# A change to a kernel

A Trainium2 kernel in raw Bass. Each change is traced through the code before it is run; then its result is given, and at the end why.

## The inputs

From the reference program:

~~~python
kernel_name = 'mk_sandwich_d2_jaxref_r8_1cc07a'
~~~

The reference program's inputs, by name, type and shape:

~~~text
L0_attn_hidden_states: float32 [4, 512, 512]
L0_attn_Wq: float32 [512, 512]
L0_attn_Wkv: float32 [512, 32]
L0_attn_Wo: float32 [512, 512]
L0_ffn_q_scales: float32 [512, 16]
L0_ffn_q_vals: int32 [512, 16, 32]
L0_ffn_bias: float32 [512]
L1_attn_Wq: float32 [4096, 512]
L1_attn_Wkr: float32 [512, 512]
L1_attn_Wdk: float32 [512, 512]
L1_attn_Wupk: float32 [512, 512]
L1_attn_Wupv: float32 [1024, 512]
L1_attn_Wo: float32 [512, 4096]
L1_ffn_w_gate: float32 [8, 170, 64]
L1_ffn_w_up: float32 [8, 170, 64]
L1_ffn_w_down: float32 [8, 64, 170]
~~~

## The kernel

This version passes the check below. Parts that the changes do not touch are left out, as marked.

~~~python
from contextlib import ExitStack
import concourse.bass as bass
import numpy as np
from concourse import mybir
ALU = mybir.AluOpType
ACT = mybir.ActivationFunctionType
AX = mybir.AxisListType
F32 = mybir.dt.float32
F16 = mybir.dt.float16
I32 = mybir.dt.int32
RMAX = bass.bass_isa.ReduceOp.max
RADD = bass.bass_isa.ReduceOp.add
P = 128
B, S, D = 4, 512, 512
KT = D // P
TT = S // P
# ... lines 17 to 29 left out
HG = H1 // G1
UP = 64 + E1
WK = E1 + E1
HID = 1360
HT = -(-HID // P)
OH, OD = HID // 8, D // 8
# ... lines 36 to 39 left out
class Chain:
    def __init__(self, eng, sem):
        self.eng, self.sem, self.n = eng, sem, 0
    def tick(self, ins):
        ins.then_inc(self.sem, 1)
        self.n += 1
    def settle(self):
        self.eng.wait_ge(self.sem, self.n)
# ... lines 48 to 63 left out
    def sem(self, name):
        s = self.stack.enter_context(self.nc.semaphore(name))
        self.sems.append(s)
        return s
def split_matrices(nc, sc, tag, jobs, gm, rg, before={}, after={}, middle={}):
# ... lines 69 to 80 left out
    with nc.Block() as block:
        @block.sync
        def _(sp):
            before.get("sync", nothing)(sp)
            for i, job in enumerate(jobs):
                for dst, src in job[1]:
                    sp.dma_start(dst, src).then_inc(s_ld[i], 16)
# ... lines 88 to 98 left out
        def _(dve):
            before.get("vector", nothing)(dve)
            ch = Chain(dve, s_dv)
            for i, job in enumerate(jobs):
                raw = flat(job[2])
# ... lines 104 to 113 left out
            for i, job in enumerate(jobs):
# ... lines 115 to 120 left out
                dve.scalar_tensor_tensor(flat(job[4]), flat(job[2]), rg[:, i:i + 1], flat(job[3]),
                                         ALU.mult, ALU.subtract).then_inc(s_lo, 1)
# ... lines 123 to 130 left out
def layer0(nc, A, W0, C, K0, xT, x2_dram):
    with ExitStack() as stack:
        sc = Scope(nc, stack)
# ... lines 134 to 140 left out
        xf, aT, sl, row = K0.xf, K0.aT, K0.sl, K0.row
# ... lines 142 to 145 left out
        on = sc.sb("heads_normed", [P, TT, D])
# ... lines 147 to 171 left out
        st = sc.sb("st", [P, 2, TT, 6])
# ... lines 173 to 187 left out
        s_ad = sc.sem("s_rows_added")
# ... lines 189 to 279 left out
        filled, emptied, counted = {}, {}, {}
# ... lines 281 to 318 left out
        with nc.Block() as block:
            @block.sync
            def _(sp):
                def stack_queries(g):
                    sp.wait_ge(s_qd, g + 1)
                    if g >= GP:
                        sp.wait_ge(*filled[("x", GP * (g - GP) + 3, 4)])
# ... lines 326 to 339 left out
                for n in STEPS:
# ... lines 341 to 358 left out
                    if b is not None and b < LAST:
                        sp.wait_ge(s_ad, TT * (add_no["a2", b] + 1))
# ... lines 361 to 366 left out
            def _(pool):
# ... lines 368 to 379 left out
                def norm_heads(p):
                    b = p // PAIRS
                    pool.wait_ge(s_ro, p + 1)
                    if p % GP == 0 and b >= 1:
                        pool.wait_ge(*filled[("o", b - 1, p % PAIRS // GP)])
# ... lines 385 to 392 left out
                def weights_hi(p):
# ... lines 394 to 399 left out
                    pool.tensor_tensor(ph[1][:, p % 2, 4, :], px[:, p % 2, 4, :], ph[0][:, p % 2, 4, :],
                                       ALU.subtract).then_inc(s_wc, 1)
                def add_rows(u, tiles):
# ... lines 403 to 405 left out
                    for t in tiles:
                        pool.wait_ge(s_nm, TT * norm_no[u] + t + 1)
                        y = ya if kind == "a1" else yb
                        pool.tensor_tensor(xb[:, t, :], xb[:, t, :], y[:, t, :], ALU.add).then_inc(s_ad, 1)
# ... lines 410 to 429 left out
            def _(pe):
# ... lines 431 to 511 left out
                def half(u, i):
# ... lines 513 to 525 left out
                    if i:
                        ins.then_inc(filled[u][0], 1)
# ... lines 528 to 584 left out
            def _(act):
# ... lines 586 to 593 left out
                def hi4(u):
                    act.wait_ge(*filled[u])
                    kind, b, t = u
                    if t == 0 and kind == "n1":
                        act.wait_ge(*filled[("q", GP * (b - 1) + 3)])
# ... lines 599 to 604 left out
                def evacuate(u):
# ... lines 606 to 608 left out
                    elif kind == "K":
                        act.wait_ge(*filled[u])
# ... lines 611 to 613 left out
                    elif kind == "V":
                        act.wait_ge(*filled[u])
                        if b >= 2:
                            act.wait_ge(*filled[("pv", PAIRS * (b - 1) - 1)])
# ... lines 618 to 620 left out
                    elif kind == "q":
                        g = u[1]
                        act.wait_ge(*filled[u])
# ... lines 624 to 627 left out
                    elif kind == "y":
                        act.wait_ge(*filled[u])
# ... lines 630 to 633 left out
                def normalise(u):
                    kind, b = u
                    src = {"n1": xf, "a1": ya, "a2": yb, "n2": xb, "n3": xb}[kind]
                    dst = {"n1": xf, "a1": ya, "n2": ya, "a2": yb, "n3": yb}[kind]
                    act.wait_ge(s_rs, norm_no[u] + 1)
                    if kind in ("n2", "n3"):
                        act.wait_ge(s_ad, TT * (add_no["a" + str(int(kind[1]) - 1), b] + 1))
                    for t in range(TT):
                        act.activation(dst[:, t, :], src[:, t, :], ACT.Identity, scale=rs[:, t:t + 1],
                                       bias=nb[:, t:t + 1]).then_inc(s_nm, 1)
                def exponential(p, i):
                    if p >= 2 and i in (0, 2, 4):
                        act.wait_ge(*((s_wl, 2 * (p - 2) + 1), (s_wl, 2 * (p - 2) + 2), (s_wc, p - 1))[i // 2])
                    act.wait_ge(*filled[("x", p, i)])
                    act.activation(px[:, p % 2, i, :], bank_of(("x", p, i))[:, :], ACT.Exp,
                                   scale=unit[:, 0:1]).then_inc(s_ed, 1)
                def copy_heads(p):
                    act.wait_ge(*filled[("pv", p)])
# ... lines 652 to 655 left out
                def maxima_hi(g):
                    act.wait_ge(*filled[("m", g)])
# ... lines 658 to 661 left out
                def stack_keys(b):
                    for i, k in enumerate((kz, ks)):
                        act.wait_ge(s_kb, 2 * b + i + 1)
                        if b >= 2:
                            act.wait_ge(*filled[("x", PAIRS * (b - 1) - 1, 4)])
                        for e, half in enumerate(("even", "odd")):
                            act.activation(k[:, b % 2, e, :], kb[:, i, :], ACT.Copy,
                                           scale=row[half][:, 0:1]).then_inc(s_kr, 1)
# ... lines 670 to 691 left out
                for k, t in tail_rows:
                    src, dst = ((ya, ya), (xb, ya), (yb, yb), (xb, yb))[k]
# ... lines 694 to 701 left out
            def _(dve):
# ... lines 703 to 728 left out
                def statistics(t, src):
                    ch.tick(dve.bn_stats(st[:, int(src is xf), t, :], src[:, t, :]))
# ... lines 731 to 738 left out
                def lo4(u):
                    dve.wait_ge(s_th, filled[u][1])
                    dve.tensor_tensor(transposed(u, 1), bank_of(u)[:, :].rearrange("p (k c) -> p k c", c=P),
                                      transposed(u, 0), ALU.subtract).then_inc(s_tl, 1)
                def stack_keys(u):
                    b = u[1]
                    dve.wait_ge(s_kh, b + 1)
                    dve.tensor_tensor(kk[1][:, :], bank_of(u)[:, :], kk[0][:, :], ALU.subtract).then_inc(s_kd, 1)
# ... lines 747 to 754 left out
                    dve.tensor_scalar(kb[:, 1, :], kb[:, 0, :], row["max"][:, 0:1], None, ALU.add).then_inc(s_kb, 1)
                def evacuate(u):
# ... lines 757 to 761 left out
                    elif kind == "V":
                        dve.wait_ge(s_vh, b + 1)
                        dve.tensor_tensor(v2[:, b % 2, :, EV:EV + E0],
                                          bank_of(u)[:, 0:TT * E0].rearrange("p (t e) -> p t e", e=E0),
                                          v2[:, b % 2, :, 0:E0], ALU.subtract).then_inc(s_vd, 1)
                    elif kind == "q":
                        dve.wait_ge(s_qh, b + 1)
                        dve.scalar_tensor_tensor(qq[1][:, b % 2, :], bank_of(u)[:, :], fq[:, 0:1], qq[0][:, b % 2, :],
                                                 ALU.mult, ALU.subtract).then_inc(s_qd, 1)
# ... lines 771 to 773 left out
                    elif kind == "f":
                        dve.wait_ge(*filled[u])
# ... lines 776 to 781 left out
                def maximise(p, which):
                    g, pp = p // GP, p % GP
                    if g >= 2 and pp == 0:
                        dve.wait_ge(*filled[("m", g - 2)])
                    m4 = mx[:, g % 2, 0:32].rearrange("p (e a t) -> p e a t", e=2, t=TT)
                    for i in which:
                        bank = bank_of(("s", p, i))
                        dve.wait_ge(*filled[("s", p, i)])
# ... lines 790 to 798 left out
                def weights_lo(p, i):
# ... lines 800 to 803 left out
                    dve.tensor_tensor(ph[1][:, p % 2, c, :], px[:, p % 2, c, :], ph[0][:, p % 2, c, :],
                                      ALU.subtract).then_inc(s_wl, 1)
# ... lines 806 to 811 left out
                def maxima_lo(g):
                    dve.wait_ge(s_mh, g + 1)
                    dve.scalar_tensor_tensor(mh[1][:, g % 2, :], bank_of(("m", g))[0:32, 0:P], -1.0 / MAXU,
                                             mh[0][:, g % 2, :], ALU.mult, ALU.subtract).then_inc(s_md, 1)
# ... lines 816 to 821 left out
                for n in STEPS:
# ... lines 823 to 841 left out
                    for u in norms_at(n):
# ... lines 843 to 845 left out
                        for t in range(TT):
                            if kind == "n1":
                                statistics(t, xf)
                            elif kind in ("n2", "n3"):
                                dve.wait_ge(s_ad, TT * add_no["a" + str(int(kind[1]) - 1), b] + t + 1)
# ... lines 851 to 883 left out
class FirstRows:
# ... lines 885 to 893 left out
        self.row = {n: keep.sb(f"row_{n}", [P, 1]) for n in ("hi", "lo", "pos", "max", "even", "odd")}
# ... lines 895 to 898 left out
        self.st = sc.sb("first_st", [P, TT, 6])
# ... lines 900 to 914 left out
        self.ch = None
# ... lines 916 to 931 left out
    def statistics(self, dve):
        ch = self.ch = Chain(dve, self.s_dv)
        dve.wait_ge(self.s_x, 16)
        for t in range(TT):
            ch.tick(dve.bn_stats(self.st[:, t, :], self.xf[:, t, :]))
        ch.settle()
        for t in range(TT):
            ch.tick(dve.bn_aggr(self.mv[:, t, :], self.st[:, t, :]))
        ch.settle()
        dve.tensor_scalar(self.ve[:, :], self.mv[:, :, 1], EPS, None, ALU.add).then_inc(self.s_ve, 1)
    def normalise(self, act):
        act.wait_ge(self.s_rs, 1)
        for t in range(TT):
            act.activation(self.xf[:, t, :], self.xf[:, t, :], ACT.Identity, scale=self.rs[:, t:t + 1],
                           bias=self.nb[:, t:t + 1]).then_inc(self.s_nm, 1)
# ... lines 947 to 960 left out
    def low(self, dve, banks):
        for t in range(TT):
            dve.wait_ge(self.s_hi, t + 1)
            dve.tensor_tensor(self.aT[1][:, :, t * P:(t + 1) * P], banks[t][:, :].rearrange("p (k c) -> p k c", c=P),
                              self.aT[0][:, :, t * P:(t + 1) * P], ALU.subtract).then_inc(self.s_lo, 1)
    def constants(self, dve):
        ch, row, ident = self.ch, self.row, self.C["ident"]
# ... lines 968 to 992 left out
class FusedUpProjections:
# ... lines 994 to 999 left out
        self.bank = [sc.ps(f"fu_bank{i}", [P, S]) for i in range(8)]
# ... lines 1001 to 1004 left out
        self.tiles = [(m, n) for n in range(self.NU // S) for m in range(KT)]
    def load(self, sp, part):
        if part == 0:
            sp.dma_start(self.wd[:, :, :], self.A["wdk1"].rearrange("(k p) n -> p k n", p=P)).then_inc(self.s_ld[0], 16)
        else:
            c = slice((part - 1) * S, part * S)
            sp.dma_start(self.wu[:, :, c], self.A["wup1"][:, c].rearrange("(k p) n -> p k n", p=P)).then_inc(
                self.s_ld[part], 16)
    def bank_of(self, i):
        return self.bank[(i if i < 4 else i + 4) % 8]
    def multiply(self, pe, rows):
        pe.wait_ge(self.s_ld[0], 16)
        for i, (m, n) in enumerate(self.tiles):
            pe.wait_ge(self.s_ld[n + 1], 16)
            if i == 4:
                rows.transpose(pe, self.bank[4:8])
# ... lines 1021 to 1032 left out
    def store(self, sp):
        for i, (m, n) in enumerate(self.tiles):
            sp.wait_ge(self.s_e, i + 1)
            sp.dma_start(self.dram[m * P:(m + 1) * P, n * S:(n + 1) * S], self.fused[:, i, :]).then_inc(self.s_o, 16)
        sp.wait_ge(self.s_o, 16 * len(self.tiles))
class FeedForwardStart:
    def __init__(self, keep, A, C):
        self.A, self.C = A, C
        self.raw_kv = keep.sb("raw_kv", [P, KT, WK])
        self.up = keep.sb("tern_compact_up", [P, 8, OH], F16)
        self.scale = keep.sb("tern_scale", [P, 3])
        self.half = keep.sb("half", [P, 3])
        self.nhalf = keep.sb("nhalf", [P, 3])
# ... lines 1046 to 1048 left out
        n = OH * D // P
        self.gate = spare[:, 0:n].bitcast(F16).rearrange("p (c o) -> p c o", c=8)
        self.compact = (self.gate, self.up[:, :, :])
        self.st = spare[:, n:n + 6 * TT].rearrange("p (t s) -> p t s", s=6)
# ... lines 1053 to 1056 left out
    def prepare(self, sc, raw_q, raw_o, xT, yacc, x2_dram):
        def flat(ap):
            return ap[:, :, :].rearrange("p a b -> p (a b)")
        n = 8 * OH
        self.raw = [flat(raw_q)[:, 0:n], flat(raw_o)[:, 0:n], flat(self.raw_kv)[:, 0:OH * D // P]]
        self.above = [flat(raw_q)[:, n:n + n // 2], flat(raw_o)[:, n:n + n // 2]]
# ... lines 1063 to 1068 left out
        self.s_cp = sc.sem("s2_compact_ternary")
# ... lines 1070 to 1072 left out
        self.s_nd = sc.sem("s2_ready_to_add")
        self.s_ad = sc.sem("s2_x_added")
        self.s_xn = sc.sem("s2_normed_rows")
# ... lines 1076 to 1078 left out
        self.ch = None
    def row(self, t):
        return self.yacc[:, t, :]
    def on_sync(self, sp, i, free):
        if i == 2:
            free("q")
            for h in range(2):
                sp.dma_start(self.raw[0][h * 64:(h + 1) * 64, :], self.A["w_gate"]).then_inc(self.s_ld[0], 16)
            free("kv")
            sp.dma_start(self.raw[2], self.A["w_down_once"]).then_inc(self.s_ld[2], 16)
        if i == 7:
# ... lines 1090 to 1096 stand in the diff
        if i == 9:
            for k in range(3):
# ... lines 1099 to 1111 stand in the diff
        if self.ch is None:
            self.ch = Chain(dve, self.s_dv)
        ch, scale = self.ch, self.scale
        GATE, UPW, DOWN = range(3)
        def abs_sum(k, loads):
# ... lines 1117 to 1154 stand in the diff
            ch.settle()
            ch.tick(dve.tensor_scalar(self.half[:, :], scale[:, :], 0.5, None, ALU.mult))
            ch.tick(dve.tensor_scalar(self.nhalf[:, :], scale[:, :], -0.5, None, ALU.mult))
            ch.tick(dve.tensor_scalar(self.kup[:, :], scale[:, GATE:GATE + 1], 16.0, TINY, ALU.mult, ALU.max))
            ch.settle()
            ch.tick(dve.tensor_tensor(self.cdn[:, :], self.kup[:, :], scale[:, UPW:UPW + 1], ALU.mult))
# ... lines 1161 to 1177 stand in the diff
            ins = pe.transpose(out[:, k * P:(k + 1) * P], self.nb[:, t, k * P:(k + 1) * P], self.C["ident"][:, :])
        ins.then_inc(self.s_tf, 1)
    def high(self, act, t, bank):
        act.wait_ge(self.s_tf, t + 1)
        act.activation(self.xT[0][:, :, t * P:(t + 1) * P], bank[:, :].rearrange("p (k c) -> p k c", c=P),
                       ACT.Copy).then_inc(self.s_th, 1)
    def low(self, dve, t, bank):
        dve.wait_ge(self.s_th, t + 1)
        dve.tensor_tensor(self.xT[1][:, :, t * P:(t + 1) * P], bank[:, :].rearrange("p (k c) -> p k c", c=P),
                          self.xT[0][:, :, t * P:(t + 1) * P], ALU.subtract).then_inc(self.s_tl, 1)
def attention1(nc, A, C, F, xT, yacc, x2_dram, fused_dram):
    with ExitStack() as stack:
        sc = Scope(nc, stack)
        NB = B * G1
        NH = NB * HG
# ... lines 1193 to 1215 left out
        pr = [sc.sb("probs_hi", [P, 2, TRIW], F16), sc.sb("probs_lo", [P, 2, TRIW], F16)]
# ... lines 1217 to 1221 left out
        bank = [sc.ps(f"bank1_{i}", [P, S]) for i in range(8)]
# ... lines 1223 to 1273 left out
        STEPS = range(NH + WO_LAG + 1)
        def projected(n):
            out = [("k", 0)] if n == 0 else []
            if 0 <= n < NH:
                out.append(("q", n))
                if n % HG == 1:
                    out.append(("v", n // HG))
                if n % HG == 3 and n // HG + 1 < NB:
                    out.append(("k", n // HG + 1))
            return out
# ... lines 1284 to 1290 stand in the diff
            if 0 <= n - 2 < NH:
                fillings += [("s", n - 2, i) for i in range(3)]
            if 0 <= n - PV_LAG < NH:
                fillings.append(("pv", n - PV_LAG))
            if 0 <= n - WO_LAG < NH:
                fillings.append(("wo", n - WO_LAG))
            fillings += turned(n)
        place = {u: i for i, u in enumerate(fillings)}
# ... lines 1299 to 1312 left out
        def bank_of(u):
            return bank[place[u] % 8]
# ... lines 1315 to 1328 left out
        for n in STEPS:
            for m in maxima.get(n, []):
                max_no[m] = len(max_no)
            for p in pieces.get(n, []):
                piece_no[p] = len(piece_no)
        def piece(p):
# ... lines 1335 to 1337 left out
            if kind == "q":
                c = slice(h * P, (h + 1) * P)
                return wq[0][:, :, c], wq[1][:, :, c], raw_q[:, :, c], GQ
            c = slice(0, P) if kind == "k" else slice(P, WK)
            return wkv[0][:, :, c], wkv[1][:, :, c], raw_kv[:, :, c], GKV
        with nc.Block() as block:
            @block.sync
            def _(sp):
                def transpose(m):
                    for a, done in ((0, s_ph), (1, s_pl)):
                        sp.wait_ge(done, m + 1)
# ... lines 1349 to 1354 left out
                for n in STEPS:
                    g, i = n // PG, n % PG
                    if i == 1 and g + 1 < G1:
                        if g >= 1:
                            sp.wait_ge(s_wl, piece_no["v", g, 0] + 1)
                        for dst, src in load_kv(g + 1):
                            sp.dma_start(dst, src).then_inc(s_lkv, 16)
# ... lines 1362 to 1470 left out
            def _(act):
# ... lines 1472 to 1479 left out
                def roped_hi(u):
                    i = rope_no[u]
                    act.wait_ge(s_qf, i + 1)
                    if u[0] == "k":
                        if u[1] >= 2:
                            act.wait_ge(s_sf, 3 * HG * (u[1] - 1))
                        dst = kT[0][:, u[1] % 2, :]
                    else:
                        if u[1] >= 3:
                            act.wait_ge(s_sf, 3 * (u[1] - 2))
                        dst = qT[0][:, u[1] % 3, :]
                    act.activation(dst, qf[:, i % 2, :], ACT.Copy).then_inc(s_qh, 1)
# ... lines 1492 to 1518 left out
                def weights_hi(p):
                    kind, g, h = p
                    hi, _, raw, i = piece(p)
# ... lines 1522 to 1529 left out
                    act.activation(hi, raw, ACT.Copy, scale=rg[:, i:i + 1]).then_inc(s_wh, 1)
# ... lines 1531 to 1549 left out
            def _(dve):
                ch = Chain(dve, s_dv)
                def probs_lo(m):
                    dve.wait_ge(s_ph, m + 1)
                    for t in range(TT):
                        c = slice(TRI[t], TRI[t] + P * (t + 1))
                        ins = dve.scalar_tensor_tensor(pr[1][:, m % 2, c], xp[:, m % 3, c], rl[:, m % 3, t:t + 1],
                                                       pr[0][:, m % 2, c], ALU.mult, ALU.subtract)
                    ins.then_inc(s_pl, 1)
                def roped_lo(u):
# ... lines 1560 to 1562 left out
                    dve.tensor_tensor(lo, qf[:, i % 2, :], hi, ALU.subtract).then_inc(s_ql, 1)
# ... lines 1564 to 1570 left out
                def values_lo(u):
                    dve.wait_ge(s_vh, u[1] + 1)
                    dve.tensor_tensor(flat(v[1][:, u[1] % 2, :, :]), bank_of(u)[:, :],
                                      flat(v[0][:, u[1] % 2, :, :]), ALU.subtract).then_inc(s_rd, 1)
                def masked_scores(m):
                    for i, tiles in enumerate(TILES):
                        col = 0
                        dve.wait_ge(s_sf, 3 * m + i + 1)
                        for t in tiles:
# ... lines 1580 to 1599 left out
                def outputs_lo(m):
                    bg, h = m // HG, m % HG
                    dve.wait_ge(s_oh, m + 1)
                    dve.tensor_tensor(oT[1][:, bg % 2, :, h, :],
                                      bank_of(("pv", m))[:, :].rearrange("p (t c) -> p t c", c=P),
                                      oT[0][:, bg % 2, :, h, :], ALU.subtract).then_inc(s_od, 1)
                def row_max(m):
                    i, g = m
                    sem, count, raw = ((s_lkv, 5 * 16 * g, raw_kv), (s_lq, 16 * g, raw_q),
                                       (s_lo, 16 * (g + 1), raw_o))[i]
                    dve.wait_ge(sem, count)
                    dve.tensor_reduce(am[:, i:i + 1], flat(raw[:, :, :]), AX.X, ALU.max,
                                      apply_absolute_value=True).then_inc(s_am, 1)
                def reciprocal(m):
                    i, g = m
                    dve.wait_ge(s_gm, max_no[m] + 1)
                    ch.tick(dve.tensor_scalar(gm[:, i:i + 1], gm[:, i:i + 1], TINY, None, ALU.max))
                    ch.settle()
                    dve.reciprocal(rg[:, i:i + 1], gm[:, i:i + 1]).then_inc(s_rg, 1)
                    dve.wait_ge(s_rg, max_no[m] + 1)
                    if i == GO:
                        ch.tick(dve.tensor_scalar(cy[:, g % 2:g % 2 + 1], gm[:, GKV:GKV + 1], gm[:, GO:GO + 1],
                                                  None, ALU.mult))
                        ch.settle()
                    if i == GQ:
                        score_scale(g)
                def score_scale(g):
                    ch.tick(dve.tensor_scalar(cs[:, g % 2:g % 2 + 1], gm[:, GQ:GQ + 1], gm[:, GKV:GKV + 1],
                                              -E1 ** -0.5, ALU.mult, ALU.mult))
                    ch.settle()
                def weights_lo(p):
                    hi, lo, raw, i = piece(p)
                    dve.wait_ge(s_wh, piece_no[p] + 1)
# ... lines 1633 to 1640 stand in the diff
                        add_projection(n - 1 - WO_LAG)
                    for u in projected(n):
                        if u[0] == "v":
                            values_lo(u)
                        else:
# ... lines 1646 to 1651 stand in the diff
                    for p in pieces.get(n, []):
                        weights_lo(p)
                    for m in maxima.get(n, []):
                        row_max(m)
                    for m in inverted.get(n, []):
# ... lines 1657 to 1662 left out
def feed_forward1(nc, A, C, F, xT, yacc, x2_dram, out):
    with ExitStack() as stack:
        sc = Scope(nc, stack)
        tg = sc.sb("tern_gate", [P, KT, HID], F16)
        tu = sc.sb("tern_up", [P, KT, HID], F16)
        td = sc.sb("tern_down", [P, HT, D], F16)
        raw_down = sc.sb("raw_down", [P, HT, D])
        above = sc.sb("above_half", [P, D], F16)
# ... lines 1671 to 1677 left out
        st = sc.sb("st3", [P, 2, TT, 6])
# ... lines 1679 to 1681 left out
        bank_g = [sc.ps(f"bank_g{i}", [P, S]) for i in range(2)]
        bank_u = [sc.ps(f"bank_u{i}", [P, S]) for i in range(2)]
# ... lines 1684 to 1688 left out
        LAST = B - 1
        s_sg = sc.sem("s3_signs_loaded")
        s_dl = sc.sem("s3_down_loaded")
        s_x = sc.sem("s3_x_loaded")
# ... lines 1693 to 1698 stand in the diff
        s_rs = sc.sem("s3_rstd")
        s_nd = sc.sem("s3_ready_to_add")
        s_ad = sc.sem("s3_x_added")
        s_yn = sc.sem("s3_y_normed")
        s_xn = sc.sem("s3_normed_rows")
# ... lines 1704 to 1706 left out
        s_gf = sc.sem("s3_gate_filled")
        s_uf = sc.sem("s3_up_filled")
# ... lines 1709 to 1711 left out
        s_hl = sc.sem("s3_hidden_lo")
        s_yf = sc.sem("s3_y_filled")
        s_yd = sc.sem("s3_y_out")
        s_fin = sc.sem("s3_final")
# ... lines 1716 to 1729 stand in the diff
        norms = []
        for b in range(B):
            if b >= 1:
                norms.append(("y", b - 1))
            if b < LAST:
                norms += [("a", b + 1), ("n", b + 1)]
        norm_no = {u: i for i, u in enumerate(norms)}
        with nc.Block() as block:
            @block.sync
            def _(sp):
# ... lines 1740 to 1746 left out
                for b in range(B):
# ... lines 1748 to 1750 left out
                    if b + 1 < LAST:
                        sp.wait_ge(s_ad, TT * (b + 1))
# ... lines 1753 to 1755 left out
                    sp.dma_start(out[LAST, t * P:(t + 1) * P, :], yb[:, t, :]).then_inc(s_out, 16)
                sp.wait_ge(s_out, 16 * (LAST + TT))
            @block.gpsimd
            def _(pool):
# ... lines 1760 to 1767 stand in the diff
                    pool.tensor_tensor(x, x, sgn[0:w, k, :].unsqueeze(2).to_broadcast([w, 8, OD]),
                                       ALU.mult).then_inc(s_td, 1)
                for b in range(B):
                    if b >= 1:
                        rstd(("y", b - 1))
                        for t in range(TT):
                            pool.wait_ge(s_yn, TT * (b - 1) + t + 1)
                            pool.tensor_tensor(yb[:, t, :], row(b - 1, t), yb[:, t, :], ALU.add).then_inc(s_fin, 1)
                    if b < LAST:
                        rstd(("a", b + 1))
                        pool.wait_ge(s_x, 16 * (b + 1))
                        for t in range(TT):
                            pool.wait_ge(s_nd, TT * b + t + 1)
                            pool.tensor_tensor(row(b + 1, t), xb[:, t, :], nb[:, t, :], ALU.add).then_inc(s_ad, 1)
# ... lines 1782 to 1786 left out
            def _(pe):
                def transpose(b, t):
                    n = (b - 1) * TT + t
                    pe.wait_ge(s_xn, n + 1)
                    if n >= 2:
                        pe.wait_ge(s_tl, n - 1)
                    for k in range(KT):
                        ins = pe.transpose(bank_t[n % 2][:, k * P:(k + 1) * P], nb[:, t, k * P:(k + 1) * P],
                                           C["ident"][:, :])
# ... lines 1796 to 1806 stand in the diff
                            for c in range(2):
                                ins = pe.matmul(bank[i % 2][0:w, :], tern[:, k, m * P:m * P + w],
                                                xT[c][:, k, b * S:(b + 1) * S], start=(k == 0 and c == 0),
                                                stop=(k == KT - 1 and c == 1))
                        ins.then_inc(filled, 1)
                def down(b, t):
# ... lines 1813 to 1815 left out
                    for m in range(HT):
                        w = width(m)
                        if t == 0:
                            if b == 0:
                                pe.wait_ge(s_td, m + 1)
# ... lines 1821 to 1836 left out
            def _(act):
                def block_copy(eng, dst, src, s):
                    eng.activation(dst, src, ACT.Copy, scale=s).then_inc(s_ea, 1)
                def silu(b, m):
                    i, w = b * HT + m, width(m)
                    act.wait_ge(s_gf, i + 1)
                    if i >= 2:
                        act.wait_ge(s_hf, i - 1)
                    act.activation(sl[0:w, i % 2, :], bank_g[i % 2][0:w, :], ACT.Silu,
# ... lines 1846 to 1855 left out
                for c in range(2):
                    expand(act, c, ACT_UNITS, block_copy)
                for b in range(B):
                    for m in range(HT + 1):
# ... lines 1860 to 1863 left out
                        if b == 0 and m + 2 < 8:
                            expand(act, m + 2, ACT_UNITS, block_copy)
# ... lines 1866 to 1869 left out
            def _(dve):
                ch = Chain(dve, s_dv)
                def block_copy(eng, dst, src, s):
                    eng.tensor_scalar(dst, src, s, None, ALU.mult).then_inc(s_ev, 1)
                def ternary_down(k):
# ... lines 1875 to 1878 left out
                    ch.tick(dve.tensor_scalar(above[0:w, :], raw_down[0:w, k, :], F.half[0:w, DOWN:DOWN + 1], None,
                                              ALU.is_gt))
                    ch.settle()
                    dve.scalar_tensor_tensor(td[0:w, k, :], raw_down[0:w, k, :], F.nhalf[0:w, DOWN:DOWN + 1],
                                             above[0:w, :], ALU.is_lt, ALU.subtract).then_inc(s_tm, 1)
                def hidden(b, m):
                    i, w = b * HT + m, width(m)
                    dve.wait_ge(s_uf, i + 1)
# ... lines 1887 to 1890 left out
                    dve.scalar_tensor_tensor(hf[0:w, i % 2, :], bank_u[i % 2][0:w, :], kup[0:w, 0:1],
                                             sl[0:w, i % 2, :], ALU.mult, ALU.mult).then_inc(s_hf, 1)
                def hidden_lo(b, m):
# ... lines 1894 to 1896 left out
                    dve.tensor_tensor(hT[1][0:w, m, :], hf[0:w, i % 2, :], hT[0][0:w, m, :],
                                      ALU.subtract).then_inc(s_hl, 1)
                def transposed_lo(b, t):
                    n, c = (b - 1) * TT + t, slice(b * S + t * P, b * S + (t + 1) * P)
                    dve.wait_ge(s_th, n + 1)
                    dve.tensor_tensor(xT[1][:, :, c], bank_t[n % 2][:, :].rearrange("p (k c) -> p k c", c=P),
                                      xT[0][:, :, c], ALU.subtract).then_inc(s_tl, 1)
                def statistics(i, t, src):
                    ch.tick(dve.bn_stats(st[:, i, t, :], src))
                def variance(i):
                    ch.settle()
                    for t in range(TT):
                        ch.tick(dve.bn_aggr(mv[:, t, :], st[:, i, t, :]))
                    ch.settle()
                    dve.tensor_scalar(ve[:, :], mv[:, :, 1], EPS, None, ALU.add).then_inc(s_ve, 1)
                def normalise(u, dst, src, done):
                    dve.wait_ge(s_rs, norm_no[u] + 1)
                    for t in range(TT):
                        dve.tensor_scalar(dst(t), src(t), mv[:, t, 0:1], rs[:, t:t + 1], ALU.subtract,
                                          ALU.mult).then_inc(done, 1)
                def front(b):
                    def sums(tiles, ready):
                        for t in tiles:
                            if ready:
                                dve.wait_ge(s_ad, TT * (b - 1) + t + 1)
                            statistics(1, t, row(b, t))
# ... lines 1923 to 1925 left out
                    def first_normed():
                        if b >= 2:
                            dve.wait_ge(s_tf, TT * (b - 1))
                        normalise(("a", b), lambda t: nb[:, t, :], lambda t: row(b, t), s_nd)
                    def second_variance():
                        dve.wait_ge(s_nd, TT * b)
                        sums((2, 3), True)
                        variance(1)
                    def second_normed():
                        normalise(("n", b), lambda t: nb[:, t, :], lambda t: row(b, t), s_xn)
                    return [lambda: sums((0, 1), False), first_variance, first_normed, lambda: sums((0, 1), True),
                            second_variance, second_normed]
                def y_normed(b):
                    normalise(("y", b), lambda t: yb[:, t, :], lambda t: yb[:, t, :], s_yn)
                def y_out(b, t):
# ... lines 1941 to 1946 left out
                    statistics(0, t, yb[:, t, :])
                def last_rows(t):
                    ch.settle()
                    if t == 0:
                        dve.wait_ge(s_yn, TT * LAST)
                    ch.tick(dve.bn_aggr(mv[:, t, :], st[:, 0, t, :]))
                    ch.settle()
                    dve.tensor_scalar(ve[:, t:t + 1], mv[:, t, 1:2], EPS, None, ALU.add).then_inc(s_ve, 1)
                    dve.wait_ge(s_rs, len(norms) + t + 1)
                    dve.tensor_scalar(yb[:, t, :], yb[:, t, :], mv[:, t, 0:1], rs[:, t:t + 1], ALU.subtract,
                                      ALU.mult).then_inc(s_yn, 1)
# ... lines 1958 to 1964 stand in the diff
                        rest = front(1)
                        pieces = dict(zip((8, 9, 11), rest))
                    else:
                        pieces = {0: lambda: variance(0), 1: lambda: y_normed(b - 1)}
                        if b < LAST:
                            pieces.update(zip((2, 3, 4, 6, 7, 9), front(b + 1)))
                    for m in range(HT + 1):
                        if m < HT:
                            hidden(b, m)
# ... lines 1974 to 1980 stand in the diff
                            pieces[m]()
                    for t in range(TT):
                        y_out(b, t)
                        if b == 0 and t == 0:
# ... lines 1985 to 1992 left out
def build(nc, A, out, stages=4):
    x2_dram = nc.dram_tensor("x2_scratch", [B, S, D], F32).ap()
    fused_dram = nc.dram_tensor("fused_scratch", [D, G1 * UP], F32).ap()
    with ExitStack() as stack:
        sc = Scope(nc, stack)
        C = {"ident": sc.sb("ident", [P, P]), "mhalf": sc.sb("mhalf", [P, 8])}
        xT = [sc.sb("xT_hi", [P, KT, B * S], F16), sc.sb("xT_lo", [P, KT, B * S], F16)]
        with ExitStack() as first:
# ... lines 2001 to 2006 left out
            with ExitStack() as second:
                ss = Scope(nc, second)
                raw = {n: ss.sb(f"raw_{n}", [P, KT, w], F32)
# ... lines 2010 to 2029 left out
                def first_rows(act):
                    rows.normalise(act)
                    fuse.copy(act, range(4))
                    rows.high(act, fuse.bank[4:8])
                def rows_and_constants(dve):
                    rows.low(dve, fuse.bank[4:8])
# ... lines 2036 to 2039 left out
                for n, loads in (("wq", [(raw["wq"][:, :, :], km(A["wq0"]))]),
                                 ("wkv", [(raw["wkv"][:, :, 0:P], km(A["wk0"])),
                                          (raw["wkv"][:, :, P:P + E0], km(A["wv0"]))]),
                                 ("wo", [(raw["wo"][:, :, :], km(A["wo0"]))]),
                                 ("wf", [(codes[:, :, :], km(A["codes"])), (qsc[:, :, :], km(A["qscales"]))])):
                    job = [n, loads, raw[n][:, :, :], W0[n][0][:, :, :], W0[n][1][:, :, :]]
# ... lines 2046 to 2048 left out
                split_matrices(nc, ss, "w0", jobs, W0["gm"], rg, {"sync": first_loads, "gpsimd": clear_constants, "vector": rows.statistics,
                                "scalar": first_rows},
                               {"sync": other_loads, "tensor": lambda pe: fuse.multiply(pe, rows),
                                "scalar": lambda act: fuse.copy(act, range(4, len(fuse.tiles)))},
# ... lines 2053 to 2141 left out
~~~

## The check

Each version is built for the chip and then run in the instruction-level simulator with its race detector on. The run must end, and the outputs must be finite and agree with the reference within bounds. A version can fail by a data race, a semaphore race, a deadlock, NaN or inf, wrong values, a read of memory that it has not written, or a refusal by the build. The simulator fills memory that was never written with NaN and refuses most reads of bytes that still belong to an earlier tile.

## Change 1, to the kernel above

~~~diff
--- before.py
+++ after.py
@@ -1090,7 +1090,7 @@
             free("o")
             for h in range(2):
                 sp.dma_start(self.raw[1][h * 64:(h + 1) * 64, :], self.A["w_up"]).then_inc(self.s_ld[1], 16)
-        if i == 12:
+        if i == 15:
             sp.wait_ge(self.s_cp, 2)
             sp.dma_start(self.xb[:, :, :], self.x2[0].rearrange("(t p) d -> p t d", p=P)).then_inc(self.s_x, 16)
     def on_pool(self, pool, i):
@@ -1099,13 +1099,13 @@
                 pool.wait_ge(self.s_am, k + 1)
                 j = (0, 2, 1)[k]
                 pool.partition_all_reduce(self.scale[:, j:j + 1], self.am[:, j:j + 1], P, RADD).then_inc(self.s_gm, 1)
-        if i in (15, 18):
-            n = (15, 18).index(i)
+        if i in (16, 20):
+            n = (16, 20).index(i)
             pool.wait_ge(self.s_ve, n + 1)
             pool.tensor_tensor(self.rs, self.ve, self.C["mhalf"][:, 0:TT], ALU.pow).then_inc(self.s_rs, 1)
-        if i == 16:
+        if i in (17, 18):
             pool.wait_ge(self.s_x, 16)
-            for t in range(TT):
+            for t in (2 * i - 34, 2 * i - 33):
                 pool.wait_ge(self.s_nd, t + 1)
                 pool.tensor_tensor(self.row(t), self.xb[:, t, :], self.nb[:, t, :], ALU.add).then_inc(self.s_ad, 1)
     def on_vector(self, dve, i):
@@ -1117,38 +1117,44 @@
             dve.wait_ge(self.s_ld[k], 16 * loads)
             dve.tensor_reduce(self.am[:, k:k + 1], self.raw[k], AX.X, ALU.add,
                               apply_absolute_value=True).then_inc(self.s_am, 1)
-        def statistics():
-            for t in range(TT):
-                ch.tick(dve.bn_stats(self.st[:, t, :], self.row(t)))
+        def statistics(t, added):
+            if added:
+                dve.wait_ge(self.s_ad, t + 1)
+            ch.tick(dve.bn_stats(self.st[:, t, :], self.row(t)))
+            if t < TT - 1:
+                return
             ch.settle()
             for t in range(TT):
                 ch.tick(dve.bn_aggr(self.mv[:, t, :], self.st[:, t, :]))
             ch.settle()
             dve.tensor_scalar(self.ve, self.mv[:, :, 1], EPS, None, ALU.add).then_inc(self.s_ve, 1)
-        def normalise(n, done):
+        def normalise(n, tiles, done):
             dve.wait_ge(self.s_rs, n)
-            for t in range(TT):
+            if n == 1:
+                dve.wait_ge(self.s_cp, 2)
+            for t in tiles:
                 dve.tensor_scalar(self.nb[:, t, :], self.row(t), self.mv[:, t, 0:1], self.rs[:, t:t + 1],
                                   ALU.subtract, ALU.mult).then_inc(done, 1)
-        def ternary(k):
+        def ternary(k, h):
             raw, above, n = self.raw[k], self.above[k], 4 * OH
             dst = self.compact[k].rearrange("p c o -> p (c o)")
-            for h in range(2):
-                c = slice(h * n, (h + 1) * n)
-                ch.settle()
-                ch.tick(dve.tensor_scalar(above, raw[:, c], self.half[:, k:k + 1], None, ALU.is_gt))
-                ch.settle()
-                ins = dve.scalar_tensor_tensor(dst[:, c], raw[:, c], self.nhalf[:, k:k + 1], above, ALU.is_lt,
-                                               ALU.subtract)
-                if h == 0:
-                    ch.tick(ins)
-            ins.then_inc(self.s_cp, 1)
+            c = slice(h * n, (h + 1) * n)
+            ch.settle()
+            ch.tick(dve.tensor_scalar(above, raw[:, c], self.half[:, k:k + 1], None, ALU.is_gt))
+            ch.settle()
+            ins = dve.scalar_tensor_tensor(dst[:, c], raw[:, c], self.nhalf[:, k:k + 1], above, ALU.is_lt,
+                                           ALU.subtract)
+            if h == 0:
+                ch.tick(ins)
+            else:
+                ins.then_inc(self.s_cp, 1)
         if i == 4:
             abs_sum(0, 2)
+        if i == 5:
             abs_sum(2, 1)
         if i == 8:
             abs_sum(1, 2)
-        if i == 9:
+        if i == 10:
             dve.wait_ge(self.s_gm, 3)
             ch.tick(dve.tensor_scalar(scale[:, 0:2], scale[:, 0:2], 0.5 / (OH * D), None, ALU.mult))
             ch.tick(dve.tensor_scalar(scale[:, 2:3], scale[:, 2:3], 1.0 / (OH * D), None, ALU.mult))
@@ -1161,17 +1167,17 @@
             ch.settle()
             ch.tick(dve.reciprocal(self.kup[:, :], self.kup[:, :]))
             ch.tick(dve.tensor_tensor(self.cdn[:, :], self.cdn[:, :], scale[:, DOWN:DOWN + 1], ALU.mult))
-        if i in (10, 11):
-            ternary(i - 10)
-        if i in (14, 17):
-            if i == 17:
-                dve.wait_ge(self.s_ad, TT)
-            statistics()
-        if i == 15:
-            dve.wait_ge(self.s_cp, 2)
-            normalise(1, self.s_nd)
-        if i == 18:
-            normalise(2, self.s_xn)
+        if i in (11, 12, 13, 14):
+            ternary((i - 11) // 2, (i - 11) % 2)
+        if i in (12, 13, 14, 15):
+            statistics(i - 12, False)
+        if i in (16, 17):
+            normalise(1, (2 * i - 32, 2 * i - 31), self.s_nd)
+        if i in (18, 19):
+            statistics(2 * i - 36, True)
+            statistics(2 * i - 35, True)
+        if i == 20:
+            normalise(2, range(TT), self.s_xn)
     def turn(self, pe, t, out):
         pe.wait_ge(self.s_xn, t + 1)
         for k in range(KT):
@@ -1284,7 +1290,7 @@
         def roped(n):
             return [u for u in projected(n) if u[0] != "v"]
         def turned(n):
-            return {NH + 3: [("t", 0), ("t", 1)], NH + 4: [("t", 2), ("t", 3)]}.get(n, [])
+            return {NH + 5: [("t", 0), ("t", 1)], NH + 6: [("t", 2), ("t", 3)]}.get(n, [])
         fillings = []
         for n in STEPS:
             fillings += projected(n)
@@ -1633,8 +1639,6 @@
                     dve.scalar_tensor_tensor(lo, raw, rg[:, i:i + 1], hi, ALU.mult, ALU.subtract).then_inc(s_wl, 1)
                 score_scale(0)
                 for n in STEPS:
-                    if 0 <= n - 3 < NH:
-                        probs_lo(n - 3)
                     for u in roped(n - 1):
                         roped_lo(u)
                     if 0 <= n - 1 - WO_LAG < NH:
@@ -1646,6 +1650,9 @@
                             times_cos(u)
                     if 0 <= n - 2 < NH:
                         masked_scores(n - 2)
+                    if 0 <= n - 3 < NH:
+                        probs_lo(n - 3)
+                    if 0 <= n - 2 < NH:
                         sum_reciprocal(n - 2)
                     if 0 <= n - PV_LAG < NH:
                         outputs_lo(n - PV_LAG)
@@ -1693,6 +1700,7 @@
         s_dv = sc.sem("s3_dve_steps")
         s_ev = sc.sem("s3_blocks_by_dve")
         s_ea = sc.sem("s3_blocks_by_act")
+        s_ep = sc.sem("s3_blocks_by_pool")
         s_tm = sc.sem("s3_down_thresholded")
         s_td = sc.sem("s3_down_ternary")
         s_ve = sc.sem("s3_variance")
@@ -1716,14 +1724,15 @@
         s_out = sc.sem("s3_stored")
         unit, sign = octonion_table()
         ACT_UNITS = (4, 5, 6, 7)
-        OURS = tuple(i for i in range(8) if i not in ACT_UNITS)
+        POOL_UNITS = (2, 3)
+        DVE_UNITS = (0, 1)
         def width(m):
             return min(P, HID - m * P)
         def row(b, t):
             return yacc[:, b * TT + t, :]
         def expand(eng, c, units, done):
-            for i in units:
-                for n, whole in enumerate((tg, tu)):
+            for n, whole in enumerate((tg, tu)):
+                for i in units:
                     h = i % 2 * 64
                     dst = whole[h:h + 64, i // 2, c * OH:(c + 1) * OH]
                     done(eng, dst, F.compact[n][h:h + 64, int(unit[i, c]), :], -float(sign[i, c]))
@@ -1760,8 +1769,19 @@
                 def rstd(u):
                     pool.wait_ge(s_ve, norm_no[u] + 1)
                     pool.tensor_tensor(rs[:, :], ve[:, :], C["mhalf"][:, 0:TT], ALU.pow).then_inc(s_rs, 1)
+                blocks = Chain(pool, s_ep)
+                def block_copy(eng, dst, src, s):
+                    blocks.settle()
+                    blocks.tick(eng.tensor_scalar(dst, src, s, None, ALU.mult))
+                for c in range(3):
+                    expand(pool, c, POOL_UNITS, block_copy)
                 pool.wait_ge(s_sg, 16)
                 for k in range(HT):
+                    if k + 3 < 8:
+                        if k:
+                            pool.wait_ge(s_td, k)
+                        expand(pool, k + 3, POOL_UNITS, block_copy)
+                        blocks.settle()
                     w = width(k)
                     x = td[0:w, k, :].rearrange("p (c o) -> p c o", c=8)
                     pool.wait_ge(s_tm, k + 1)
@@ -1796,11 +1816,12 @@
                     ins.then_inc(s_tf, 1)
                 def gate_and_up(b, m):
                     i, w = b * HT + m, width(m)
-                    if b == 0:
-                        c = (m * P + w - 1) // OH
-                        pe.wait_ge(s_ev, 2 * len(OURS) * (c + 1))
-                        pe.wait_ge(s_ea, 2 * len(ACT_UNITS) * (c + 1))
-                    for bank, tern, filled in ((bank_g, tg, s_gf), (bank_u, tu, s_uf)):
+                    for j, (bank, tern, filled) in enumerate(((bank_g, tg, s_gf), (bank_u, tu, s_uf))):
+                        if b == 0:
+                            c = (m * P + w - 1) // OH
+                            pe.wait_ge(s_ev, len(DVE_UNITS) * (2 * c + j + 1))
+                            pe.wait_ge(s_ep, len(POOL_UNITS) * (2 * c + j + 1))
+                            pe.wait_ge(s_ea, len(ACT_UNITS) * (2 * c + j + 1))
                         if i >= 2:
                             pe.wait_ge(s_hf, i - 1)
                         for k in range(KT):
@@ -1958,7 +1979,7 @@
                     dve.wait_ge(s_yn, TT * LAST + t + 1)
                     dve.tensor_tensor(yb[:, t, :], row(LAST, t), yb[:, t, :], ALU.add).then_inc(s_fin, 1)
                 for c in range(2):
-                    expand(dve, c, OURS, block_copy)
+                    expand(dve, c, DVE_UNITS, block_copy)
                 for b in range(B):
                     pieces = {}
                     if b == 0:
@@ -1974,7 +1995,7 @@
                         if m >= 1:
                             hidden_lo(b, m - 1)
                         if b == 0 and m + 2 < 8:
-                            expand(dve, m + 2, OURS, block_copy)
+                            expand(dve, m + 2, DVE_UNITS, block_copy)
                         if b == 0 and m < HT:
                             ternary_down(m)
                         if m in pieces:
~~~

### Trace

1. Hunks in order.
- `on_sync`: the x2 load into `xb` moves from i 12 to 15.
- `on_pool`: `pow` moves from (15, 18) to (16, 20); the adds are split over 17 and 18.
- `on_vector`: statistics, normalise and ternary are cut into pieces; `abs_sum(2,1)` goes to 5, the scale block to 10.
- `turned`: transposes go from NH+3/4 to NH+5/6, which shifts `place` and the banks.
- `probs_lo(n-3)` goes after `masked_scores(n-2)`; it touches `pr[1]`, `xp`, `rl`, `s_ph`, `s_pl`.
- Phase 3: new `s_ep`; `POOL_UNITS` (2, 3), `DVE_UNITS` (0, 1); `expand` has matrices outside and units inside.
- Pool makes blocks with `tensor_scalar`; the PE waits are split per matrix.

2. Step numbers. The old second normalise sat at i=18 and its turn at NH+3; the new pair is i=20 and NH+5. If i=16 is n=NH, both turns come one step after their normalise. `STEPS` ends at NH+WO_LAG, so NH+6 needs WO_LAG of at least 6. WO_LAG is left out. The `wo` units number one per head index and each fills one [P,S] bank, so four heads correspond to four row tiles, and the first tile needs the fourth head's `pv`. That makes WO_LAG roughly PV_LAG+4, with PV_LAG at least 3. NH+6 then fits.

3. Does `statistics(0)` at i=12 read `row(0)` too early? The old version read all rows at i=14, so row 3, added by `add_projection(n-1-WO_LAG)` at i=4+WO_LAG, was ready by 14. Thus WO_LAG is at most 10, and row 0 is added at 1+WO_LAG, at most 11. The new reads come at 12, 13, 14 and 15, each at least a step later than its row. Is the same-engine write settled? At 12, 13 and 14 `ternary` runs `ch.settle()` first; row 3 at 15 is a step further away than before. The add's own tick is left out, as is the call order within a step.

4. Scale and ternary by hand. `abs_sum` 0 at i=4, 2 at 5, 1 at 8 gives `s_am` 1, 2, 3, matching the pool's `j = (0, 2, 1)[k]` at 9. Vector waits `s_gm` 3 at 10, after the pool's trip 9. `half` and `nhalf` are ticked and settled inside that block. Ternary runs (0,0), (0,1), (1,0), (1,1) at 11 to 14. Each starts with `ch.settle()`, settles between `above` and its reader, and h=1 increments `s_cp`: 1 at 12, 2 at 14. In (0,1) `above` is rewritten after the (0,0) reader ticked, and the settle covers that.

5. Can `xb` or `nb` overwrite raw bytes still in use? Their placement is left out. The load still has `sp.wait_ge(self.s_cp, 2)`, and `normalise` with n=1 waits on the same count. `st` lies at `spare[:, n:...]` with n=680 words, behind `gate`, so the early statistics at 12 to 14 do not touch gate bytes.

6. Handshakes from 15 on. Vector 15 ends with `s_ve` 1; pool 16 waits it and raises `s_rs` 1; vector 16 makes `s_nd` 1, 2 from tiles (0, 1), vector 17 tiles (2, 3). Pool 17 has tiles 2*17-34=0 and 1, waiting `s_nd` 1, 2; pool 18 has 2 and 3. Vector 18 reads rows 0, 1 after `s_ad` 1, 2; vector 19 rows 2, 3. There t=3 aggregates and gives `s_ve` 2. Pool 20 and vector 20 follow. No wait looks forward.

7. Overwrites in that chain. `rs` at pool 20 replaces bytes read by the first normalise: pool had waited `s_nd` 4. `nb` at vector 20 replaces bytes pool read: vector waited `s_ad` 4 at 19. `mv` at 19 follows the normalise reads through `s_nd` and `s_ad`. All are ordered by semaphore, not by queue order.

8. Moving `probs_lo`. Does anything before it now lack its wait? `masked_scores(n-2)` may fill slot (n-2)%3; that slot's previous reader is `probs_lo(n-5)`, run in step n-2, which had waited `s_ph` n-4. `probs_lo(n-3)` uses slot (n-3)%3, a different one. `sum_reciprocal(n-2)` writes another `rl` slot as well. `roped_lo` uses `qf` and the roped operands; the printed ACT code ties those to `s_qf`, `s_qh` and `s_sf`, not to `s_ph`.

9. Can that move form a cycle? `masked_scores(n-2)` waits `s_sf`. The filling order puts `s(n-2)` before `pv(n-PV_LAG)`, so its scores need only earlier `pv` units. At PV_LAG 3 the latest is `pv(n-4)`, whose low parts were made in step n-1. The sync queue's `transpose` waits `s_pl` m+1, merely later in the step. The ACT exponential and its waits are left out; slot reuse by three needs only `probs_lo(n-5)`.

10. The banks of the turned units are recomputed from `fillings`; the counts that empty them are in left-out lines. Their `xT` columns belong to batch 0, whose projections end near i=3.

11. Pool blocks. Operands are fp16 SBUF slices at partitions 0:64 and 64:128 with an immediate; PSUM is not touched, so the pool engine may do it. Units 2 and 3 write k=1, units 0 and 1 k=0, 4 to 7 k=2, 3: disjoint and covering 0 to 7. The sources were written in the preceding block. Each block settles on `s_ep`.

12. Counts. Per c, pool makes gate 2, up 2. For column c and matrix j the wait is 2*(2c+j+1): c=0 gives 2, 4; c=3 gives 14, 16; c=7 gives 30, 32, the pool total 8*4=32. Vector has the same numbers; ACT has 4*(2c+j+1), up to 64. All three use `expand` with the matrix outermost, so the gate count implies all gate blocks to c.

13. Pool against vector: is there a cycle? Pool makes c=0, 1, 2, then c=3 at k=0 before its first `s_tm` wait. PE tiles m=0..10 need c=0,1,2,3,3,4,5,6,6,7,7. Tile 5 needs c=4, pool trip k=1, which needs `s_tm` 1 from vector m=0. Tile 6 needs k=2 and thus `s_tm` 2; tile 7 needs k=3 and `s_tm` 3; tile 9 needs c=7 at k=4 and `s_tm` 4. Vector gives `s_tm` m+1 at trip m, well before. `wait_ge(s_td, k)` names pool's own completed products. Trips k=5 to 10 expand nothing, and `rstd(("a", 1))` comes after them as before.

14. Vector itself: c=0, 1 up front, then m+2 after `hidden(0, m)`; tile m never needs c above m. `OURS` has no printed use left. A use in a left-out line cannot be seen.

15. Weighing. No fault was found. The riskiest new access is the early `bn_stats` of `row(t)` at i=12 to 15, closed by the bound from the old i=14 read and the settles in `ternary`. Next is the split gate wait, closed by `for n, whole in enumerate((tg, tu))` being outermost. What remains is in unseen lines: WO_LAG, bank emptying and the placement of `spare`. The forecast is a pass.

Verdict before the run: it passes the check (chance of passing: 80 in 100).

### Result

The version passed the check. It also gave the right result on a Trainium2 chip.

## Why change 1 passed

A near version failed with a data race:

~~~text
RaceCondition: Serialization hazard (Pool instruction with Q7 core 0 reading SBUF partitions 64-79 then Pool instruction with Q7 core 4 reading SBUF partitions 64-79): the earlier instruction is Pool instruction #939 and engine Pool is only synchronized with Pool instructions through #927 when the current instruction issues; two Q7 cores both reading, or both writing, the same 16 SBUF partitions at the same time can corrupt data and hang the Pool engine (seen on trn2 hardware). Make the Pool engine wait for the earlier instruction's completion before it issues the current one.
Earlier instruction:
[cut]
~~~

From that version to this one:

~~~diff
--- before.py
+++ after.py
@@ -1770,6 +1770,8 @@
                     pool.wait_ge(s_ve, norm_no[u] + 1)
                     pool.tensor_tensor(rs[:, :], ve[:, :], C["mhalf"][:, 0:TT], ALU.pow).then_inc(s_rs, 1)
+                blocks = Chain(pool, s_ep)
                 def block_copy(eng, dst, src, s):
-                    eng.tensor_scalar(dst, src, s, None, ALU.mult).then_inc(s_ep, 1)
+                    blocks.settle()
+                    blocks.tick(eng.tensor_scalar(dst, src, s, None, ALU.mult))
                 for c in range(3):
                     expand(pool, c, POOL_UNITS, block_copy)
@@ -1777,5 +1779,8 @@
                 for k in range(HT):
                     if k + 3 < 8:
+                        if k:
+                            pool.wait_ge(s_td, k)
                         expand(pool, k + 3, POOL_UNITS, block_copy)
+                        blocks.settle()
                     w = width(k)
                     x = td[0:w, k, :].rearrange("p (c o) -> p c o", c=8)
~~~

The easiest break was on the Pool queue. In `expand`, unit 3 has `h = i % 2 * 64`, so its operands start at partition 64 and Q7 core 0 handles 64-79. The product on `td[0:w, k, :]` starts at partition 0, so core 4 handles 64-79. The message supplies the deciding rule: two cores must not both read, or both write, the same 16 partitions at once, and Pool must wait for the earlier instruction. The Trainium skill's GPSIMD reference adds that consecutive Pool instructions are no barrier between cores.

The near version only incremented `s_ep`. Its message, core 0 then core 4 on 64-79, likely names a unit 3 block followed by a product; "through #927" against #939 shows that the later Pool instructions were unwaited. The trailing `blocks.settle()` now puts the wait before each product that follows new blocks. The reverse pair, product k-1 then a unit 3 block, is held by `pool.wait_ge(s_td, k)`; a version lacking only that wait was not run. Units 2 and 3 occupy disjoint halves, each with cores 0 to 3, so the settle inside `block_copy` orders no cross-core pair among them. The earlier kernel had no half-partition blocks on Pool here.

The trace in hindsight. Steps 11 and 13 come nearest: they quote the settles and `s_td`, but treat them as ordering and as a cycle risk. No step maps Q7 cores for starts 0 and 64, so the real hazard was not closed, and step 15 ranks the early `bn_stats` as riskiest. Recounted, the c list is 0,1,2,3,3,4,5,6,6,7,7, column 7 waits 30 and 32, ACT ends at 64, and `gate` takes 680 words. Steps 2 and 3 rest on an unseen WO_LAG and call order, step 5 on the placement of `spare`, step 9 on a supposed PV_LAG, and step 10 on unseen bank emptying. The pass, in the simulator and on the chip, settles these doubts for this version.

To carry over. When Pool work on operands starting at partition 64 is placed beside Pool work starting at 0, map the Q7 cores from each start and require a completion wait in both directions wherever different cores meet the same 16 partitions.
